# A change to a kernel

A Trainium2 kernel in raw Bass. Each change is traced through the code before it is run; then its result is given, and at the end why.

## The inputs

The reference program's inputs, by name, type and shape:

~~~text
L0_attn_x: float32 [4, 1024, 256]
L0_attn_norm_scale: float32 [256]
L0_attn_w_in: float32 [256, 1024]
L0_attn_conv_w: float32 [4, 1, 512]
L0_attn_conv_b: float32 [512]
L0_attn_A_log: float32 [512, 16]
L0_attn_D: float32 [512]
L0_attn_w_xproj: float32 [512, 48]
L0_attn_w_dt: float32 [16, 512]
L0_attn_b_dt: float32 [512]
L0_attn_w_out: float32 [512, 256]
L0_ffn_norm_weight: float32 [256]
L0_ffn_router_w: float32 [8, 256]
L0_ffn_sw1: float32 [256, 1024]
L0_ffn_sb1: float32 [1024]
L0_ffn_sw2: float32 [1024, 256]
L0_ffn_sb2: float32 [256]
L0_ffn_ew1: float32 [8, 256, 1024]
L0_ffn_eb1: float32 [8, 1024]
L0_ffn_ew2: float32 [8, 1024, 256]
L0_ffn_eb2: float32 [8, 256]
~~~

## The kernel

This version passes the check below. Parts that the changes do not touch are left out, as marked.

~~~python
from contextlib import ExitStack
import concourse.bass as bass
from concourse import mybir
ALU = mybir.AluOpType
ACT = mybir.ActivationFunctionType
F32 = mybir.dt.float32
I32 = mybir.dt.int32
U32 = mybir.dt.uint32
AX_X = mybir.AxisListType.X
ds = bass.ds
P = 128
TC = 512
NSUB = TC // P
class Chain:
    def __init__(self, eng, sem):
        self.eng, self.sem, self.before, self.n = eng, sem, 0, 0
    def start(self, before):
        self.before, self.n = before, 0
# ... lines 19 to 24 left out
def build(nc, x, norm_scale, w_in, conv_w, conv_b, A_log, D_skip, w_xproj, w_dt, b_dt, w_out,
          norm_weight, router_w, sw1, sb1, sw2, sb2, ew1, eb1, ew2, eb2, out):
    NB, L, D = x.shape
    T = NB * L
    NT = T // TC
    HALVES = L // TC
    NSUBS = T // P
    DI = w_in.shape[1] // 2
    CH = DI // P
    N = A_log.shape[1]
    R = w_dt.shape[0]
    K = conv_w.shape[0]
    DC = D // P
    E, H = eb1.shape
    HC = H // P
    O = ew2.shape[2]
    TOPK = 2
    MC = 2 * CH
# ... lines 43 to 66 left out
    with ExitStack() as whole:
        def sem(name):
            return whole.enter_context(nc.semaphore(name))
        def alloc(ctx):
            return lambda name, shape, dt=F32: ctx.enter_context(nc.sbuf_tensor(name, shape, dt))
        sb = alloc(whole)
        xall = sb("xall", [P, NSUBS, D])
        ident = sb("ident", [P, P])
# ... lines 75 to 85 left out
        psP = whole.enter_context(nc.psum_tensor("psP", [P, 2, TC], F32))
        def vec(name, i=0):
            a = vec_at[name] + i
            return vecs[:, a:a + 1]
# ... lines 90 to 100 left out
        xr = sb("xr", [P, NSUB, D])
        xnT = sb("xnT", [P, DC, TC])
        xraw = sb("xraw", [P, 2, CH, TC + K - 1])
        xs = sb("xs", [P, CH, TC])
        res = sb("res", [P, 2, CH, TC])
        delta = sb("delta", [P, 2, CH, TC])
        u = sb("u", [P, 2, CH, TC])
        spe = sb("spe", [P, CH, TC])
        spr = sb("spr", [P, CH, TC])
        proj = sb("proj", [R + 2 * N, TC])
        NX = 3
        X = sb("X", [P, NX, CH, TC])
# ... lines 113 to 171 left out
        gat = sb("gat", [P, 2, NSUB, TOPK, D])
# ... lines 173 to 175 left out
        fin = sb("fin", [P, 2, NSUB, D])
# ... lines 177 to 182 left out
        s_setup = sem("s_setup")
        s_ssq = sem("s_ssq")
        xr_ready = sem("xr_ready")
        p_full = sem("p_full")
        p_free = [sem(f"p_free{i}") for i in range(2)]
# ... lines 188 to 193 stand in the diff
        sp_link = sem("sp_link")
        delta_ready = sem("delta_ready")
        u_ready = sem("u_ready")
        bx_ready = sem("bx_ready")
        dA_ready = sem("dA_ready")
# ... lines 199 to 241 left out
        slots4_ready = sem("slots4_ready")
        gathered = [sem(f"gathered{i}") for i in range(2)]
        v4_ready = sem("v4_ready")
        sq4_ready = sem("sq4_ready")
        f_link = sem("f_link")
# ... lines 247 to 267 stand in the diff
            if not isinstance(count, int) or count > 0:
                eng.wait_ge(sem, count)
        def stage1_over(eng):
            for i in range(2):
                eng.wait_ge(p_free[i], NT * USES // 2)
        def stage3_over(eng):
            for i in range(2):
                eng.wait_ge(eo_out[i], 16 * (NBLK // 2))
# ... lines 276 to 278 left out
        SETUP = 3 + K * CH + CH + 1
        UBC = [len(range(i, N, NBC)) for i in range(NBC)]
        @block.gpsimd
        def _(pool):
            nc.gpsimd.memset(ident[:], 0.0).then_inc(s_const, 1)
            nc.gpsimd.memset(tri[:], 1.0).then_inc(s_const, 1)
            nc.gpsimd.memset(ones[:], 1.0).then_inc(s_const, 1)
            pool.wait_ge(s_const, 3)
            nc.gpsimd.affine_select(out=ident[:], in_=ident[:], compare_op=ALU.not_equal, fill=1.0, base=0,
# ... lines 288 to 304 stand in the diff
                pool.wait_ge(bc_here[n % NBC], tile_count(b, half, 16 * UBC[n % NBC], 16 * (n // NBC + 1)))
                after(pool, y_acc, tile_count(b, half, N, n - NX + 1 if n >= NX else 0))
# ... lines 307 to 320 stand in the diff
            nc.gpsimd.memset(base[:, 0, :], 0.0).then_inc(s_c2, 1)
            nc.gpsimd.iota(region[:], pattern=[[REGION, E]], base=0, channel_multiplier=0,
                           allow_small_or_imprecise_dtypes=True).then_inc(s_c2, 1)
            nc.gpsimd.iota(blk_no[:], pattern=[[1, NBLK]], base=0, channel_multiplier=0,
                           allow_small_or_imprecise_dtypes=True).then_inc(s_c2, 1)
            pool.wait_ge(s_c2, 5)
            nc.gpsimd.affine_select(out=lower[:], in_=lower[:], compare_op=ALU.is_gt, fill=0.0, base=0,
                                    pattern=[[1, E], [-1, E]], channel_multiplier=0).then_inc(s_c2, 1)
            def one_pass(k):
                pool.wait_ge(nrm_ready, k + 1)
                pool.wait_ge(slots_ready, k + 1)
                settled(pool)
                for j in range(TOPK):
                    for s in range(NSUB):
                        nc.gpsimd.indirect_dma_start(
                            out=rows_dram, out_offset=bass.IndirectOffsetOnAxis(ap=slots_now[:, j, s:s + 1], axis=0),
                            in_=nrm[:, s, :], in_offset=None).then_inc(scattered, 16)
            one_pass(0)
            with pool.Fori(1, NT) as k:
                one_pass(k)
            def gather(b, half):
                pool.wait_ge(slots4_ready, b * HALVES + (half + 1))
# ... lines 343 to 350 left out
            def one_pass(b):
                for half in range(HALVES):
                    gather(b, half)
            one_pass(0)
            with pool.Fori(1, NB) as b:
                one_pass(b)
        @block.sync
        def _(sp):
            sp.dma_start(xall[:], xt.rearrange("(t p) d -> p t d", p=P)).then_inc(s_x, 16)
            for name, src, n in vec_parts:
                sp.dma_start(vrows[vec_at[name]:vec_at[name] + n, :], src).then_inc(s_w1, 16)
            sp.dma_start(A_s[:], A_log.rearrange("(c p) n -> p c n", p=P)).then_inc(s_w1, 16)
            sp.dma_start(w_in_s[:], w_in.rearrange("(c p) n -> p c n", p=P)).then_inc(s_w1, 16)
            sp.dma_start(w_xp_s[:], w_xproj.rearrange("(c p) n -> p c n", p=P)).then_inc(s_w1, 16)
# ... lines 365 to 385 stand in the diff
            sp.dma_start(sw2_s[:], sw2.rearrange("(c p) n -> p c n", p=P)).then_inc(s_w2, 16)
            sp.dma_start(sb2_s[:], sb2.rearrange("(a n) -> a n", a=1).broadcast_to([P, O])).then_inc(s_w2, 16)
            for e in range(E):
                sp.dma_start(ew1_s[:, e], ew1[e].rearrange("(c p) n -> p c n", p=P)).then_inc(s_w3, 16)
                sp.dma_start(ew2_s[:, e], ew2[e].rearrange("(c p) n -> p c n", p=P)).then_inc(s_w3, 16)
            sp.wait_ge(s_c2, 6)
            for i in range(SPARE):
                sp.dma_start(rows_dram[E * REGION + i * P:E * REGION + (i + 1) * P, :], zero[:]).then_inc(zeroed, 16)
            sp.wait_ge(table_ready, 1)
            with sp.Fori(0, E) as e:
                row = sp.value_load(tail_row[0:1, ds(e, 1)], min_val=0, max_val=(E - 1) * REGION + T)
                sp.dma_start(rows_dram[ds(row, P), :], zero[:]).then_inc(zeroed, 16)
            sp.wait_ge(zeroed, 16 * (SPARE + E))
            sp.wait_ge(scattered, 16 * TOPK * NSUBS)
            sp.dma_start(eb2_s[:], eb2.rearrange("(a e) n -> a e n", a=1).broadcast_to([P, E, O])).then_inc(s_eb2, 16)
            def load_block(i, par):
                row = sp.value_load(block_row[0:1, ds(i, 1)], min_val=0, max_val=ROWS - P)
                sp.dma_start(xb[:, par, :], rows_dram[ds(row, P), :]).then_inc(xb_here[par], 16)
            def store_block(i, par):
                sp.wait_ge(eo_ready, i + 1)
                sp.dma_start(eo_dram[ds(i * P, P), :], eo[:, par, :]).then_inc(eo_out[par], 16)
            for i in range(2):
                load_block(i, i)
            def one_pass(t):
                for par in range(2):
                    sp.wait_ge(T_done, t * 2 + (par + 1))
                    load_block(t * 2 + (par + 2), par)
                    store_block(t * 2 + par, par)
# ... lines 414 to 418 left out
            def one_pass(b):
                for half in range(HALVES):
                    sp.wait_ge(fin_ready, b * HALVES + (half + 1))
                    sp.dma_start(ot.rearrange("(t p) d -> p t d", p=P)[:, ds(b * (HALVES * NSUB) + half * NSUB, NSUB), :],
                                 fin[:, half]).then_inc(out_done[half], 16)
            one_pass(0)
            with sp.Fori(1, NB) as b:
                one_pass(b)
            for half in range(HALVES):
                sp.wait_ge(out_done[half], 16 * NB)
        @block.scalar
        def _(act):
            act.wait_ge(s_x, 16)
            for t in range(NSUBS):
                ins = nc.scalar.activation(spe[:, 0, 0:D], xall[:, t, :], ACT.Square,
                                           accum_out=rstd1[:, t:t + 1]).then_inc(s_ssq, 1)
                act.wait_ge(s_ssq, t + 1)
            act.wait_ge(s_setup, 1)
            nc.scalar.activation(rstd1[:], rstd1[:], ACT.Sqrt).then_inc(s_ssq, 1)
            act.wait_ge(s_w1, W1_DMAS * 16)
            nc.scalar.activation(A_s[:], A_s[:], ACT.Exp).then_inc(s_ssq, 1)
# ... lines 440 to 479 stand in the diff
                v = n * CH + c
# ... lines 481 to 495 stand in the diff
                                 ACT.Copy).then_inc(rwT_ready, 1)
            def one_pass(k):
                act.wait_ge(v_ready, k * 2 + 1)
                nc.scalar.activation(sc[:, 1, :], sc[:, 0, :], ACT.Sqrt).then_inc(sq_ready, 1)
                act.wait_ge(x2_ready, k + 1)
                for s in range(NSUB):
                    nc.scalar.activation(junk[:], xall[:, k * NSUB + s, :], ACT.Square,
                                         accum_out=sc[:, 3, s:s + 1]).then_inc(ss_ready, 1)
                    act.wait_ge(ss_ready, k * NSUB + (s + 1))
                act.wait_ge(v_ready, k * 2 + 2)
                nc.scalar.activation(sc[:, 5, :], sc[:, 4, :], ACT.Sqrt).then_inc(sq_ready, 1)
                for d in range(DC):
                    act.wait_ge(tr_full, k * DC + (d + 1))
                    nc.scalar.activation(nT[:, d, :], psA[:, d, :], ACT.Copy,
                                         scale=vec("norm_weight", d)).then_inc(nT_ready, 1)
                act.wait_ge(logit_full, k + 1)
                nc.scalar.activation(prob[:], psA[:, 0, 0:NSUB * E].rearrange("p (s e) -> p s e", s=NSUB),
                                     ACT.Exp, scale=-1.0).then_inc(prob_ready, 1)
                for m in range(HC):
                    act.wait_ge(h_full, k * HC + (m + 1))
                    after(act, o_done, k * HC + max(m - 1, 0))
                    nc.scalar.activation(hT2[:, m % NH, :], psP[:, m % 2, :], ACT.Relu,
                                         bias=vec("sb1", m)).then_inc(relu_done, 1)
# ... lines 519 to 521 left out
            def scale_rows(i, par):
                act.wait_ge(T_done, i + 1)
                for d in range(DC):
                    ins = nc.scalar.activation(nTb[:, par, d, :], psP[:, 0, d * P:(d + 1) * P], ACT.Copy,
                                               scale=vec("norm_weight", d))
                ins.then_inc(nTb_ready, 1)
            def relu(i, par):
                act.wait_ge(hb_ready, i + 1)
                nc.scalar.activation(hT[:, par], hT[:, par], ACT.Relu).then_inc(hr_ready, 1)
            for i in range(2):
                scale_rows(i, i)
            def one_pass(t):
                for par in range(2):
                    relu(t * 2 + par, par)
                    scale_rows(t * 2 + (par + 2), par)
# ... lines 537 to 541 left out
            def one_pass(b):
                for half in range(HALVES):
                    act.wait_ge(v4_ready, b * HALVES + (half + 1))
                    nc.scalar.activation(scf[:, half, 1, :], scf[:, half, 0, :], ACT.Sqrt).then_inc(sq4_ready, 1)
            one_pass(0)
            with act.Fori(1, NB) as b:
                one_pass(b)
        @block.vector
        def _(dve):
            dve.wait_ge(s_ssq, NSUBS)
            nc.vector.tensor_scalar(rstd1[:], rstd1[:], 1.0 / D, 1e-5, ALU.mult, ALU.add).then_inc(s_setup, 1)
# ... lines 553 to 555 left out
            nc.vector.tensor_scalar(A_s[:], A_s[:], -1.0, None, ALU.mult).then_inc(s_setup, 1)
            dve.wait_ge(s_vecs, 1)
            for i in range(K * CH):
                nc.vector.tensor_scalar(convd[:, i, :], ident[:], vec("conv_w", i), None, ALU.mult).then_inc(s_setup, 1)
            for c in range(CH):
# ... lines 561 to 568 stand in the diff
                ins.then_inc(xr_ready, 1)
# ... lines 570 to 575 stand in the diff
                nc.vector.tensor_tensor_scan(X[:, n % NX, c, :], psA[:, c % 2, :], X[:, n % NX, c, :], start,
                                             ALU.mult, ALU.add).then_inc(scan_done, 1)
            def keep_state(b, half, n):
                dve.wait_ge(scan_done, tile_count(b, half, N * CH, (n + 1) * CH))
                nc.vector.tensor_copy(carry[:, :, n:n + 1], X[:, n % NX, :, TC - 1:TC]).then_inc(carry_done, 1)
            def output_step(b, half, n):
                dve.wait_ge(scan_done, tile_count(b, half, N * CH, (n + 1) * CH))
                if half == 0:
                    dve.wait_ge(carry_done, b * N + (n + 1))
                nc.vector.tensor_tensor(X[:, n % NX], X[:, n % NX],
                                        bc[:, n % NBC, 1:2, :].broadcast_to([P, CH, TC]),
                                        ALU.mult).then_inc(hc_ready, 1)
            def step(b, half, n):
                dve.wait_ge(bx_ready, tile_count(b, half, N, n + 1))
                if half and n == 0:
                    dve.wait_ge(carry_done, b * N + N)
                for c in range(CH):
                    scan(b, half, n, c)
                    if c == 0 and n and half == 0:
                        keep_state(b, half, n - 1)
                    if c == 1 and n:
# ... lines 597 to 626 stand in the diff
            link = Chain(dve, d_link)
            def tile2(k):
                rows = xall[:, ds(k * NSUB, NSUB), :]
                def row(s):
                    return xall[:, k * NSUB + s, :]
# ... lines 632 to 639 left out
                nc.vector.tensor_scalar(sc[:, 0, :], mv[:, :, 1], 1e-5, None, ALU.add).then_inc(v_ready, 1)
                dve.wait_ge(sq_ready, k * 2 + 1)
                link.done(nc.vector.reciprocal(sc[:, 2, :], sc[:, 1, :])).wait()
                for s in range(NSUB):
                    ins = nc.vector.tensor_scalar(row(s), row(s), mv[:, s, 0:1], sc[:, 2, s:s + 1],
                                                  ALU.subtract, ALU.mult)
                ins.then_inc(x2_ready, 1)
                dve.wait_ge(ss_ready, k * NSUB + NSUB)
                nc.vector.tensor_scalar(sc[:, 4, :], sc[:, 3, :], 1.0 / D, 1e-8, ALU.mult, ALU.add).then_inc(v_ready, 1)
# ... lines 649 to 657 left out
                link.done(nc.vector.tensor_scalar(prob[:], prob[:], 1.0, None, ALU.add)).wait()
# ... lines 659 to 663 left out
                link.done(nc.vector.tensor_tensor(cme[:], cme[:], lower[:].unsqueeze(1).broadcast_to([P, NSUB, E, E]),
                                                  ALU.mult)).wait()
                link.done(nc.vector.tensor_tensor(cmp[:], cmp[:], cme[:], ALU.add)).wait()
                link.done(nc.vector.tensor_reduce(rank[:], cmp[:], AX_X, ALU.add)).wait()
# ... lines 668 to 674 left out
                for s in range(NSUB):
                    link.done(nc.vector.tensor_tensor(base[:, s + 1, :], base[:, s, :],
                                                      psA[:, 1, (NSUB + s) * E:(NSUB + s + 1) * E], ALU.add)).wait()
                link.done(nc.vector.tensor_tensor(slot[:], base[:, 0:NSUB, :],
                                                  psA[:, 1, 0:NSUB * E].rearrange("p (s e) -> p s e", s=NSUB),
                                                  ALU.add)).wait()
# ... lines 681 to 686 left out
                link.done(nc.vector.tensor_reduce(picked[:], pick[:], AX_X, ALU.add)).wait()
                nc.vector.tensor_copy(slots_now[:], picked[:, TOPK:]).then_inc(slots_ready, 1)
                link.done(nc.vector.tensor_copy(rows_of[:, :, ds(k * NSUB, NSUB)], picked[:, TOPK:]))
                link.done(nc.vector.tensor_tensor(sc[:, 0, :], picked[:, 0], picked[:, 1], ALU.add)).wait()
                link.done(nc.vector.tensor_scalar(sc[:, 0, :], sc[:, 0, :], 1e-6, None, ALU.add)).wait()
                link.done(nc.vector.reciprocal(sc[:, 0, :], sc[:, 0, :])).wait()
                link.done(nc.vector.tensor_tensor(wts[:, :, ds(k * NSUB, NSUB)], picked[:, 0:TOPK],
                                                  sc[:, 0:1, :].broadcast_to([P, TOPK, NSUB]), ALU.mult)).wait()
                dve.wait_ge(o_done, k * HC + HC)
                nc.vector.tensor_tensor(rows, rows, psY[:, :, 0:O], ALU.add).then_inc(acc_done, 1)
            def one_pass(k):
                link.start(k * LINKS2)
                tile2(k)
                assert link.n == LINKS2, link.n
# ... lines 701 to 705 left out
            link.done(nc.vector.tensor_scalar(nblk[:], count, 1.0 / P, (P - 1) / (2.0 * P), ALU.mult, ALU.add)).wait()
# ... lines 707 to 731 left out
            link.done(nc.vector.tensor_tensor(past, past, shift[:, 2:3, :].broadcast_to(many), ALU.mult)).wait()
            link.done(nc.vector.tensor_reduce(shifts[:], past, AX_X, ALU.add)).wait()
# ... lines 734 to 742 left out
            def add_b1(i, par, e):
                dve.wait_ge(HT_done, i + 1)
                bias = vecs[:, ds(e * HC + vec_at["eb1"], HC)].unsqueeze(2).broadcast_to([P, HC, P])
                nc.vector.tensor_tensor(hT[:, par], psY[:, 0:2, :].rearrange("p a (c t) -> p (a c) t", t=P), bias,
                                        ALU.add).then_inc(hb_ready, 1)
            def add_b2(i, par, turn, e):
                dve.wait_ge(B_done, i + 1)
                after(dve, eo_out[par], turn * 16)
                nc.vector.tensor_tensor(eo[:, par, :], psP[:, 1, 0:O], eb2_s[:, e, :], ALU.add).then_inc(eo_ready, 1)
# ... lines 752 to 758 left out
            def one_pass(t):
                for par in range(2):
                    block3(t * 2 + par, par, t)
# ... lines 762 to 767 left out
            def hand_slots(b, half):
                nc.vector.tensor_copy(slots4[:, half], slots[:, :, ds(b * (HALVES * NSUB) + half * NSUB, NSUB)]).then_inc(
                    slots4_ready, 1)
            def tile4(b, half):
# ... lines 772 to 787 left out
                nc.vector.tensor_scalar(scf[:, half, 0, :], mvf[:, half, :, 1], 1e-5, None, ALU.add).then_inc(v4_ready, 1)
                dve.wait_ge(sq4_ready, b * HALVES + (half + 1))
# ... lines 790 to 796 left out
            for half in range(HALVES):
                hand_slots(0, half)
            def one_pass(b):
                link4.start(b * (HALVES * LINKS4))
                for half in range(HALVES):
                    tile4(b, half)
                    hand_slots(b + 1, half)
                assert link4.n == HALVES * LINKS4, link4.n
            one_pass(0)
            with dve.Fori(1, NB - 1) as b:
                one_pass(b)
            link4.start((NB - 1) * (HALVES * LINKS4))
            for half in range(HALVES):
                tile4(NB - 1, half)
        @block.tensor
        def _(pe):
            pe.wait_ge(s_const, 5)
# ... lines 814 to 842 stand in the diff
                    ins = nc.tensor.matmul(dst, convd[:, j * CH + c, :], xraw[:, half, c, j:j + TC],
# ... lines 844 to 861 stand in the diff
                    nc.tensor.matmul(psY[:, c, :], skipd[:, c, :], xs[:, c, :], start=True, stop=False)
            def add_state(b, half, n):
                pe.wait_ge(hc_ready, tile_count(b, half, N, n + 1))
                for c in range(CH):
                    ins = nc.tensor.matmul(psY[:, c, :], ident[:], X[:, n % NX, c, :],
                                           start=False, stop=(n == N - 1))
                ins.then_inc(y_acc, 1)
# ... lines 869 to 898 stand in the diff
                ins = nc.tensor.transpose(psA[:, 0, d * E:(d + 1) * E], rw[:, d * P:(d + 1) * P], ident[0:E, 0:E])
            ins.then_inc(rwT_full, 1)
            pe.wait_ge(rwT_ready, 1)
            def up(k, m):
                after(pe, relu_done, k * HC + max(m - 1, 0))
                for d in range(DC):
                    ins = nc.tensor.matmul(psP[:, m % 2, :], sw1_s[:, d, m * P:(m + 1) * P], nT[:, d, :],
                                           start=(d == 0), stop=(d == DC - 1))
                ins.then_inc(h_full, 1)
            def down(k, m):
                pe.wait_ge(relu_done, k * HC + (m + 1))
                if m == 0:
                    after(pe, acc_done, k)
                for s in range(NSUB):
                    ins = nc.tensor.matmul(psY[:, s, 0:O], hT2[:, m % NH, s * P:(s + 1) * P], sw2_s[:, m, :],
                                           start=(m == 0), stop=(m == HC - 1))
                ins.then_inc(o_done, 1)
            def positions(k):
# ... lines 917 to 921 left out
            def one_pass(k):
                pe.wait_ge(nrm_ready, k + 1)
                after(pe, slots_ready, k)
                for d in range(DC):
                    for s in range(NSUB):
                        ins = nc.tensor.transpose(psA[:, d, s * P:(s + 1) * P], nrm[:, s, d * P:(d + 1) * P], ident[:])
                    ins.then_inc(tr_full, 1)
                pe.wait_ge(nT_ready, k * DC + DC)
                for s in range(NSUB):
                    for d in range(DC):
                        ins = nc.tensor.matmul(psA[:, 0, s * E:(s + 1) * E], nT[:, d, s * P:(s + 1) * P], rwT[:, d, :],
                                               start=(d == 0), stop=(d == DC - 1))
                ins.then_inc(logit_full, 1)
                for m in range(HC):
                    up(k, m)
                    if m == HC // 2:
                        positions(k)
                    if m:
                        down(k, m - 1)
                down(k, HC - 1)
# ... lines 942 to 979 left out
            def one_pass(t):
                for par in range(2):
                    i = t * 2 + par
                    hidden_T(i, par)
                    expert_up(i + 1, 1 - par)
                    expert_down(i, par)
                    rows_T(i + 2, par, t + 1)
# ... lines 987 to 1012 left out
~~~

## The check

Each version is built for the chip and then run in the instruction-level simulator with its race detector on. The run must end, and the outputs must be finite and agree with the reference within bounds. A version can fail by a data race, a semaphore race, a deadlock, NaN or inf, wrong values, a read of memory that it has not written, or a refusal by the build. The simulator fills memory that was never written with NaN and refuses most reads of bytes that still belong to an earlier tile.

## Change 1, to the kernel above

~~~diff
--- before.py
+++ after.py
@@ -188,6 +188,9 @@
         xraw_ready = sem("xraw_ready")
         bcw_done = sem("bcw_done")
         bc_here = [sem(f"bc_here{i}") for i in range(NBC)]
+        xs_ready = sem("xs_ready")
+        res_ready = sem("res_ready")
+        r_ready = sem("r_ready")
         e_ready = sem("e_ready")
         l_ready = sem("l_ready")
         t1_ready = sem("t1_ready")
@@ -247,21 +250,31 @@
         fin_ready = sem("fin_ready")
         out_done = [sem(f"out_done{i}") for i in range(2)]
         block = whole.enter_context(nc.Block())
-        P_T, P_I, P_C, P_X, P_D, P_O = 0, DC, DC + MC, DC + MC + CH, DC + MC + CH + 1, DC + MC + 2 * CH + 1
-        USES = P_O + 2
+        ORDER = ([("T", d) for d in range(DC)] + [("I", m) for m in range(CH)] + [("C", c) for c in range(CH)]
+                 + [("I", CH), ("X", 0)] + [("D", c) for c in range(CH)]
+                 + [("I", m) for m in range(CH + 1, MC)] + [("O", 0), ("O", 1)])
+        USES = len(ORDER)
         assert USES % 2 == 1
-        def bank_of(half, pos):
-            return (half * USES + pos) % 2
-        def uses_before(b, half, pos):
-            return b * USES + (half * USES + pos) // 2
+        def place(half, use):
+            return half * USES + ORDER.index(use)
+        def skipped(b, half, use):
+            return 0 if isinstance(b, int) and b == 0 and half == 0 and use[0] != "O" else 1
+        def bank_of(half, use):
+            return place(half, use) % 2
+        def uses_before(b, half, use):
+            return b * USES + (place(half, use) // 2 - skipped(b, half, use))
         def tile_count(b, half, per, add=0):
             return b * (2 * per) + (half * per + add)
-        def pwait(eng, b, half, pos):
-            eng.wait_ge(p_full, tile_count(b, half, USES, pos + 1))
-            return psP[:, bank_of(half, pos), :]
-        def evacuated(eng, b, half, *positions):
-            for pos in positions:
-                eng.wait_ge(p_free[bank_of(half, pos)], uses_before(b, half, pos) + 1)
+        def pwait(eng, b, half, use):
+            eng.wait_ge(p_full, b * (2 * USES) + (place(half, use) + 1 - 2 * skipped(b, half, use)))
+            return psP[:, bank_of(half, use), :]
+        def evacuated(eng, b, half, *uses):
+            for use in uses:
+                eng.wait_ge(p_free[bank_of(half, use)], uses_before(b, half, use) + 1)
+        def following(b, half):
+            return (b, 1) if half == 0 else (b + 1, 0)
+        def previous(b, half):
+            return (b, 0) if half == 1 else (b - 1, 1)
         def settled(eng):
             eng.sem_inc(s_passed, 1)
         def after(eng, sem, count):
@@ -288,17 +301,16 @@
                                     pattern=[[-1, P]], channel_multiplier=1).then_inc(s_const, 1)
             nc.gpsimd.affine_select(out=tri[:], in_=tri[:], compare_op=ALU.is_gt, fill=0.0, base=0,
                                     pattern=[[1, P]], channel_multiplier=-1).then_inc(s_const, 1)
+            def correct(b, half):
+                pool.wait_ge(t1_ready, tile_count(b, half, 1, 1))
+                nc.gpsimd.tensor_tensor(spe[:], spe[:], delta[:, half], ALU.subtract).then_inc(sp_link, 1)
             def softplus_sum(b, half):
-                dl, uu = delta[:, half], u[:, half]
-                pool.wait_ge(t1_ready, tile_count(b, half, 1, 1))
-                pool.wait_ge(l_ready, tile_count(b, half, 1, 1))
-                nc.gpsimd.tensor_tensor(spe[:], spe[:], dl, ALU.subtract).then_inc(sp_link, 1)
-                nc.gpsimd.tensor_tensor(spr[:], spr[:], uu, ALU.add).then_inc(sp_link, 1)
-                pool.wait_ge(sp_link, tile_count(b, half, 2, 2))
-                nc.gpsimd.tensor_tensor(dl, spr[:], spe[:], ALU.add).then_inc(delta_ready, 1)
+                pool.wait_ge(sp_link, tile_count(b, half, 1, 1))
+                pool.wait_ge(r_ready, tile_count(b, half, 1, 1))
+                nc.gpsimd.tensor_tensor(delta[:, half], spr[:], spe[:], ALU.add).then_inc(delta_ready, 1)
+            def input_scale(b, half):
                 pool.wait_ge(delta_ready, tile_count(b, half, 1, 1))
-                evacuated(pool, b, half, P_C + CH - 2, P_C + CH - 1)
-                nc.gpsimd.tensor_tensor(uu, dl, xs[:], ALU.mult).then_inc(u_ready, 1)
+                nc.gpsimd.tensor_tensor(u[:, half], delta[:, half], xs[:], ALU.mult).then_inc(u_ready, 1)
             def input_step(b, half, n):
                 if n == 0:
                     pool.wait_ge(u_ready, tile_count(b, half, 1, 1))
@@ -307,14 +319,21 @@
                 nc.gpsimd.tensor_tensor(X[:, n % NX], u[:, half],
                                         bc[:, n % NBC, 0:1, :].broadcast_to([P, CH, TC]),
                                         ALU.mult).then_inc(bx_ready, 1)
-            def one_pass(b):
+            def period(b, half, first=False, last=False):
+                for n in range(N):
+                    input_step(b, half, n)
+                if not last:
+                    for stage in (correct, softplus_sum, input_scale):
+                        stage(*following(b, half))
+            for stage in (correct, softplus_sum, input_scale):
+                stage(0, 0)
+            period(0, 0, first=True)
+            period(0, 1)
+            with pool.Fori(1, NB - 1) as b:
                 for half in range(HALVES):
-                    softplus_sum(b, half)
-                    for n in range(N):
-                        input_step(b, half, n)
-            one_pass(0)
-            with pool.Fori(1, NB) as b:
-                one_pass(b)
+                    period(b, half)
+            period(NB - 1, 0)
+            period(NB - 1, 1, last=True)
             stage1_over(pool)
             nc.gpsimd.memset(lower[:], 1.0).then_inc(s_c2, 1)
             nc.gpsimd.memset(zero[:], 0.0).then_inc(s_c2, 1)
@@ -365,21 +384,26 @@
             sp.dma_start(w_dt_s[:], w_dt).then_inc(s_w1, 16)
             sp.dma_start(w_out_s[:], w_out.rearrange("(c p) n -> p c n", p=P)).then_inc(s_w1, 16)
             def store_bc(b, half):
-                evacuated(sp, b, half, P_X)
+                evacuated(sp, b, half, ("X", 0))
                 sp.dma_start(bc_dram[half], proj[R:R + 2 * N, :]).then_inc(bcw_done, 16)
-                sp.wait_ge(bcw_done, tile_count(b, half, 16, 16))
             def load_bc(b, half, n):
                 after(sp, hc_ready, tile_count(b, half, N, n - NBC + 1 if n >= NBC else 0))
                 src = bc_dram[half].rearrange("(w n) t -> n w t", w=2)[n:n + 1]
                 sp.dma_start(bc[:, n % NBC], src.broadcast_to([P, 2, TC])).then_inc(bc_here[n % NBC], 16)
-            def one_pass(b):
+            def period(b, half, first=False, last=False):
+                sp.wait_ge(bcw_done, tile_count(b, half, 16, 16))
+                for n in range(N):
+                    load_bc(b, half, n)
+                    if n == 10 and not last:
+                        store_bc(*following(b, half))
+            store_bc(0, 0)
+            period(0, 0, first=True)
+            period(0, 1)
+            with sp.Fori(1, NB - 1) as b:
                 for half in range(HALVES):
-                    store_bc(b, half)
-                    for n in range(N):
-                        load_bc(b, half, n)
-            one_pass(0)
-            with sp.Fori(1, NB) as b:
-                one_pass(b)
+                    period(b, half)
+            period(NB - 1, 0)
+            period(NB - 1, 1, last=True)
             stage1_over(sp)
             sp.dma_start(rw[:], router_w).then_inc(s_w2, 16)
             sp.dma_start(sw1_s[:], sw1.rearrange("(c p) n -> p c n", p=P)).then_inc(s_w2, 16)
@@ -440,40 +464,56 @@
             act.wait_ge(s_vecT, 1)
             nc.scalar.activation(vecs[:], psP[:, 0, 0:NV], ACT.Copy).then_inc(s_vecs, 1)
             act.wait_ge(s_vecs, 1)
-            def prep(b, half):
-                for d in range(DC):
-                    src = pwait(act, b, half, P_T + d)
-                    nc.scalar.activation(xnT[:, d, :], src, ACT.Copy, scale=vec("norm_scale", d)).then_inc(
-                        p_free[bank_of(half, P_T + d)], 1)
-                for m in range(CH):
-                    src = pwait(act, b, half, P_I + m)
-                    nc.scalar.activation(xraw[:, half, m, K - 1:], src, ACT.Copy).then_inc(
-                        p_free[bank_of(half, P_I + m)], 1)
+            def read(b, half, use, out_, func, rows=P, **kw):
+                src = pwait(act, b, half, use)[0:rows, :]
+                nc.scalar.activation(out_, src, func, **kw).then_inc(p_free[bank_of(half, use)], 1)
+            def read_rows(b, half, d):
+                read(b, half, ("T", d), xnT[:, d, :], ACT.Copy, scale=vec("norm_scale", d))
+            def read_in(b, half, m):
+                if m < CH:
+                    read(b, half, ("I", m), xraw[:, half, m, K - 1:], ACT.Copy)
+                else:
+                    read(b, half, ("I", m), res[:, half, m - CH, :], ACT.Copy)
+            def halo(b, half):
                 if half == 1:
-                    evacuated(act, b, 1, P_I + CH - 2, P_I + CH - 1)
+                    evacuated(act, b, 1, ("I", CH - 2), ("I", CH - 1))
                     nc.scalar.activation(xraw[:, 1, :, 0:K - 1], xraw[:, 0, :, TC:TC + K - 1],
                                          ACT.Copy).then_inc(xraw_ready, 1)
-                for m in range(CH):
-                    src = pwait(act, b, half, P_I + CH + m)
-                    nc.scalar.activation(res[:, half, m, :], src, ACT.Silu).then_inc(
-                        p_free[bank_of(half, P_I + CH + m)], 1)
-                after(act, u_ready, tile_count(b, half, 1, 0))
-                for c in range(CH):
-                    src = pwait(act, b, half, P_C + c)
-                    nc.scalar.activation(xs[:, c, :], src, ACT.Silu, bias=vec("conv_b", c)).then_inc(
-                        p_free[bank_of(half, P_C + c)], 1)
-                src = pwait(act, b, half, P_X)
-                nc.scalar.activation(proj[:], src[0:R + 2 * N, :], ACT.Copy).then_inc(
-                    p_free[bank_of(half, P_X)], 1)
-                for c in range(CH):
-                    src = pwait(act, b, half, P_D + c)
-                    nc.scalar.activation(spe[:, c, :], src, ACT.Abs, bias=vec("b_dt", c))
-                    nc.scalar.activation(spr[:, c, :], src, ACT.Relu, bias=vec("b_dt", c)).then_inc(
-                        p_free[bank_of(half, P_D + c)], 1)
-                evacuated(act, b, half, P_D + CH - 2, P_D + CH - 1)
+            def read_conv(b, half, c):
+                if c == 0:
+                    after(act, u_ready, tile_count(b, half, 1, 0))
+                read(b, half, ("C", c), xs[:, c, :], ACT.Identity, bias=vec("conv_b", c))
+            def silu_xs(b, half):
+                evacuated(act, b, half, ("C", CH - 2), ("C", CH - 1))
+                nc.scalar.activation(xs[:], xs[:], ACT.Silu).then_inc(xs_ready, 1)
+            def silu_gate(b, half):
+                evacuated(act, b, half, ("I", MC - 2), ("I", MC - 1))
+                nc.scalar.activation(res[:, half], res[:, half], ACT.Silu).then_inc(res_ready, 1)
+            def read_proj(b, half):
+                read(b, half, ("X", 0), proj[:], ACT.Copy, rows=R + 2 * N)
+            def read_dt(b, half, c):
+                src = pwait(act, b, half, ("D", c))
+                nc.scalar.activation(spe[:, c, :], src, ACT.Abs, bias=vec("b_dt", c))
+                read(b, half, ("D", c), spr[:, c, :], ACT.Relu, bias=vec("b_dt", c))
+            def exp_ln(b, half):
+                evacuated(act, b, half, ("D", CH - 2), ("D", CH - 1))
                 nc.scalar.activation(spe[:], spe[:], ACT.Exp, scale=-1.0).then_inc(e_ready, 1)
                 act.wait_ge(e_ready, tile_count(b, half, 1, 1))
                 nc.scalar.activation(u[:, half], spe[:], ACT.Ln, bias=1.0).then_inc(l_ready, 1)
+            ACT_PARTS = {(1, 1): [(read_rows, 0)], (1, 3): [(read_rows, 1)],
+                         (2, 1): [(read_in, 0)], (2, 3): [(read_in, 1)],
+                         (3, 1): [(read_in, 2)], (3, 3): [(read_in, 3), (halo,)],
+                         (4, 3): [(read_conv, 0)], (5, 3): [(read_conv, 1)], (6, 3): [(read_conv, 2)],
+                         (7, 3): [(read_conv, 3), (silu_xs,)],
+                         (8, 3): [(read_in, 4)],
+                         (9, 3): [(read_proj,)],
+                         (10, 1): [(read_dt, 0)], (10, 3): [(read_dt, 1)],
+                         (11, 1): [(read_dt, 2)], (11, 3): [(read_dt, 3), (exp_ln,)],
+                         (12, 3): [(read_in, 5)], (13, 3): [(read_in, 6)],
+                         (14, 3): [(read_in, 7), (silu_gate,)]}
+            def prep_part(at, b, half):
+                for part, *which in ACT_PARTS.get(at, ()):
+                    part(b, half, *which)
             def decay(b, half, n, c):
                 if n == 0 and c == 0:
                     act.wait_ge(delta_ready, tile_count(b, half, 1, 1))
@@ -481,15 +521,21 @@
                 after(act, scan_done, tile_count(b, half, N * CH, v - 1 if v >= 2 else 0))
                 nc.scalar.activation(psA[:, c % 2, :], delta[:, half, c, :], ACT.Exp,
                                      scale=A_s[:, c, n:n + 1]).then_inc(dA_ready, 1)
-            def one_pass(b):
+            def period(b, half, first=False, last=False):
+                for n in range(N):
+                    for c in range(CH):
+                        decay(b, half, n, c)
+                        if not last:
+                            prep_part((n, c), *following(b, half))
+            for at in sorted(ACT_PARTS):
+                prep_part(at, 0, 0)
+            period(0, 0, first=True)
+            period(0, 1)
+            with act.Fori(1, NB - 1) as b:
                 for half in range(HALVES):
-                    prep(b, half)
-                    for n in range(N):
-                        for c in range(CH):
-                            decay(b, half, n, c)
-            one_pass(0)
-            with act.Fori(1, NB) as b:
-                one_pass(b)
+                    period(b, half)
+            period(NB - 1, 0)
+            period(NB - 1, 1, last=True)
             stage1_over(act)
             act.wait_ge(rwT_full, 1)
             nc.scalar.activation(rwT[:], psA[:, 0, 0:DC * E].rearrange("p (c e) -> p c e", c=DC),
@@ -561,8 +607,10 @@
                 nc.vector.tensor_scalar(skipd[:, c, :], ident[:], vec("D", c), None, ALU.mult).then_inc(s_setup, 1)
             nc.vector.memset(xraw[:, 0, :, 0:K - 1], 0.0).then_inc(s_setup, 1)
             dve.wait_ge(s_setup, SETUP)
-            def norm_rows(b, half, k):
-                after(dve, p_full, tile_count(b, half, USES, 0))
+            def norm_rows(b, half, before=None):
+                k = b * HALVES + half
+                if before:
+                    pwait(dve, *before, ("T", DC - 1))
                 for s in range(NSUB):
                     ins = nc.vector.tensor_scalar(xr[:, s, :], xall[:, k * NSUB + s, :],
                                                   rstd1[:, ds(k * NSUB + s, 1)], None, ALU.mult)
@@ -570,6 +618,9 @@
             def one_plus_e(b, half):
                 dve.wait_ge(e_ready, tile_count(b, half, 1, 1))
                 nc.vector.tensor_scalar(delta[:, half], spe[:], 1.0, -1.0, ALU.add, ALU.add).then_inc(t1_ready, 1)
+            def relu_plus_ln(b, half):
+                dve.wait_ge(l_ready, tile_count(b, half, 1, 1))
+                nc.vector.tensor_tensor(spr[:], spr[:], u[:, half], ALU.add).then_inc(r_ready, 1)
             def scan(b, half, n, c):
                 dve.wait_ge(dA_ready, tile_count(b, half, N * CH, n * CH + c + 1))
                 start = carry[:, c, n:n + 1] if half else 0.0
@@ -597,30 +648,42 @@
                         output_step(b, half, n - 1)
             def gate(b, half):
                 dve.wait_ge(y_acc, tile_count(b, half, N, N))
-                evacuated(dve, b, half, P_I + MC - 2, P_I + MC - 1)
+                dve.wait_ge(res_ready, tile_count(b, half, 1, 1))
                 nc.vector.tensor_tensor(res[:, half], psY[:], res[:, half], ALU.mult).then_inc(z_done, 1)
-            def residual(b, half, k):
+            def residual(b, half):
+                k = b * HALVES + half
                 for j in range(2):
-                    src = pwait(dve, b, half, P_O + j).rearrange("p (s d) -> p s d", s=2)
+                    src = pwait(dve, b, half, ("O", j)).rearrange("p (s d) -> p s d", s=2)
                     rows = xall[:, ds(k * NSUB + 2 * j, 2), :]
                     nc.vector.scalar_tensor_tensor(out=rows, in0=rows, scalar=2.0, in1=src,
                                                    op0=ALU.mult, op1=ALU.add).then_inc(
-                        p_free[bank_of(half, P_O + j)], 1)
-            def one_pass(b):
+                        p_free[bank_of(half, ("O", j))], 1)
+            def period(b, half, first=False, last=False):
+                if not last:
+                    norm_rows(*following(b, half), before=(b, half))
+                for n in range(N):
+                    step(b, half, n)
+                    if n == 2 and not first:
+                        residual(*previous(b, half))
+                    if n == 12 and not last:
+                        one_plus_e(*following(b, half))
+                    if n == 13 and not last:
+                        relu_plus_ln(*following(b, half))
+                if half == 0:
+                    keep_state(b, half, N - 1)
+                output_step(b, half, N - 1)
+                gate(b, half)
+            norm_rows(0, 0)
+            one_plus_e(0, 0)
+            relu_plus_ln(0, 0)
+            period(0, 0, first=True)
+            period(0, 1)
+            with dve.Fori(1, NB - 1) as b:
                 for half in range(HALVES):
-                    k = b * HALVES + half
-                    norm_rows(b, half, k)
-                    one_plus_e(b, half)
-                    for n in range(N):
-                        step(b, half, n)
-                    if half == 0:
-                        keep_state(b, half, N - 1)
-                    output_step(b, half, N - 1)
-                    gate(b, half)
-                    residual(b, half, k)
-            one_pass(0)
-            with dve.Fori(1, NB) as b:
-                one_pass(b)
+                    period(b, half)
+            period(NB - 1, 0)
+            period(NB - 1, 1, last=True)
+            residual(NB - 1, 1)
             stage1_over(dve)
             dve.wait_ge(s_c2, 6)
             dve.wait_ge(s_w2, 4 * 16)
@@ -814,29 +877,28 @@
             pe.wait_ge(s_w1, W1_DMAS * 16)
             nc.tensor.transpose(psP[0:P, 0, 0:NV], vrows[0:NV, :], ident[0:NV, 0:NV]).then_inc(s_vecT, 1)
             pe.wait_ge(s_setup, SETUP)
-            def fill(b, half, pos):
-                i = bank_of(half, pos)
-                after(pe, p_free[i], uses_before(b, half, pos))
+            def fill(b, half, use):
+                i = bank_of(half, use)
+                after(pe, p_free[i], uses_before(b, half, use))
                 return psP[:, i, :]
-            def transposes(b, half):
+            def transposes(b, half, d):
                 pe.wait_ge(xr_ready, tile_count(b, half, 1, 1))
-                for d in range(DC):
-                    dst = fill(b, half, P_T + d)
-                    for s in range(NSUB):
-                        ins = nc.tensor.transpose(dst[:, s * P:(s + 1) * P], xr[:, s, d * P:(d + 1) * P], ident[:])
-                    ins.then_inc(p_full, 1)
+                dst = fill(b, half, ("T", d))
+                for s in range(NSUB):
+                    ins = nc.tensor.transpose(dst[:, s * P:(s + 1) * P], xr[:, s, d * P:(d + 1) * P], ident[:])
+                ins.then_inc(p_full, 1)
             def in_proj(b, half, m):
-                dst = fill(b, half, P_I + m)
+                dst = fill(b, half, ("I", m))
                 if m == 0:
-                    evacuated(pe, b, half, P_T, P_T + 1)
+                    evacuated(pe, b, half, ("T", 0), ("T", 1))
                 for d in range(DC):
                     ins = nc.tensor.matmul(dst, w_in_s[:, d, m * P:(m + 1) * P], xnT[:, d, :],
                                            start=(d == 0), stop=(d == DC - 1))
                 ins.then_inc(p_full, 1)
             def conv(b, half, c):
-                dst = fill(b, half, P_C + c)
+                dst = fill(b, half, ("C", c))
                 if c == 0:
-                    evacuated(pe, b, half, P_I + CH - 2, P_I + CH - 1)
+                    evacuated(pe, b, half, ("I", CH - 2), ("I", CH - 1))
                 if half == 1 and c == 0:
                     pe.wait_ge(xraw_ready, b + 1)
                 for j in range(K):
@@ -844,18 +906,26 @@
                                            start=(j == 0), stop=(j == K - 1))
                 ins.then_inc(p_full, 1)
             def x_proj(b, half):
-                dst = fill(b, half, P_X)
-                evacuated(pe, b, half, P_C + CH - 2, P_C + CH - 1)
+                dst = fill(b, half, ("X", 0))
+                pe.wait_ge(xs_ready, tile_count(b, half, 1, 1))
                 for c in range(CH):
                     ins = nc.tensor.matmul(dst[0:R + 2 * N, :], w_xp_s[:, c, :], xs[:, c, :],
                                            start=(c == 0), stop=(c == CH - 1))
                 ins.then_inc(p_full, 1)
             def dt_proj(b, half, c):
-                dst = fill(b, half, P_D + c)
+                dst = fill(b, half, ("D", c))
                 if c == 0:
-                    evacuated(pe, b, half, P_X)
+                    evacuated(pe, b, half, ("X", 0))
                 nc.tensor.matmul(dst, w_dt_s[:, c * P:(c + 1) * P], proj[0:R, :],
                                  start=True, stop=True).then_inc(p_full, 1)
+            PE_PARTS = {0: [(transposes, 0), (transposes, 1)], 1: [(in_proj, 0), (in_proj, 1)],
+                        2: [(in_proj, 2), (in_proj, 3)], 3: [(conv, 0)], 4: [(conv, 1)], 5: [(conv, 2)],
+                        6: [(conv, 3)], 7: [(in_proj, 4)], 8: [(x_proj,)], 9: [(dt_proj, 0), (dt_proj, 1)],
+                        10: [(dt_proj, 2), (dt_proj, 3)], 11: [(in_proj, 5)], 12: [(in_proj, 6)],
+                        13: [(in_proj, 7)]}
+            def prep_part(n, b, half):
+                for part, *which in PE_PARTS.get(n, ()):
+                    part(b, half, *which)
             def skip(b, half):
                 after(pe, z_done, tile_count(b, half, 1, 0))
                 for c in range(CH):
@@ -869,30 +939,31 @@
             def out_proj(b, half):
                 pe.wait_ge(z_done, tile_count(b, half, 1, 1))
                 for j in range(2):
-                    dst = fill(b, half, P_O + j)
+                    dst = fill(b, half, ("O", j))
                     for i in range(2):
                         s = 2 * j + i
                         for c in range(CH):
                             ins = nc.tensor.matmul(dst[:, i * D:(i + 1) * D], res[:, half, c, s * P:(s + 1) * P],
                                                    w_out_s[:, c, :], start=(c == 0), stop=(c == CH - 1))
                     ins.then_inc(p_full, 1)
-            def one_pass(b):
+            def period(b, half, first=False, last=False):
+                skip(b, half)
+                if not first:
+                    out_proj(*previous(b, half))
+                for n in range(N):
+                    if not last:
+                        prep_part(n, *following(b, half))
+                    add_state(b, half, n)
+            for n in sorted(PE_PARTS):
+                prep_part(n, 0, 0)
+            period(0, 0, first=True)
+            period(0, 1)
+            with pe.Fori(1, NB - 1) as b:
                 for half in range(HALVES):
-                    transposes(b, half)
-                    for m in range(MC):
-                        in_proj(b, half, m)
-                    for c in range(CH):
-                        conv(b, half, c)
-                    x_proj(b, half)
-                    for c in range(CH):
-                        dt_proj(b, half, c)
-                    skip(b, half)
-                    for n in range(N):
-                        add_state(b, half, n)
-                    out_proj(b, half)
-            one_pass(0)
-            with pe.Fori(1, NB) as b:
-                one_pass(b)
+                    period(b, half)
+            period(NB - 1, 0)
+            period(NB - 1, 1, last=True)
+            out_proj(NB - 1, 1)
             stage1_over(pe)
             pe.wait_ge(s_w2, 4 * 16)
             for d in range(DC):
~~~

### Trace

1. The diff, hunk by hunk.
- Semaphores `xs_ready`, `res_ready`, `r_ready` are added.
- The integer positions `P_T`..`P_O` become a list `ORDER`; `place`, `skipped`, `bank_of`, `uses_before`, `pwait` and `evacuated` compute psP banks and the counts of `p_full` and `p_free`.
- Pool: softplus is split into `correct`, `softplus_sum`, `input_scale` (spe, spr, delta, u), run for the following tile after each period's input steps.
- SP: `store_bc` for the following tile goes after load 10.
- ACT: psP reads are spread among the decays by `ACT_PARTS`; Silu on xs and res is done in place.
- DVE: `norm_rows` for the next tile opens a period, `residual(previous)` follows step 2, `one_plus_e` step 12, `relu_plus_ln` step 13.
- PE: `out_proj(previous)` follows `skip`; `PE_PARTS` spreads the preparation over n.

2. The constants. Two transposes mean DC = 2; conv 0..3 and in_proj 0..7 mean CH = 4 and MC = 8. `ORDER` is T0 T1 I0-3 C0-3 I4 X D0-3 I5-7 O0 O1, at indices 0..20, so `USES` = 21, which is odd as asserted. Preparation is 19 uses and out_proj is 2.

3. Fill order on PE: prep(0,0) takes positions 0..18, and `period(0, 0, first=True)` has no out_proj and fills prep(0,1) at 19..37. `period(0, 1)` issues out_proj(0,0) at 38 and 39, then prep(1,0) from 40. For prep the formula agrees: T0 of (0,1) is place 21 less 2 = 19, and T0 of (1,0) is 42 - 2 = 40.

4. Does the formula suit O? For (0,0), `("O", 0)` has place 19 and `skipped` 1, so `pwait` asks p_full >= 18, while O0 is the 39th increment. The wait is 21 short. The bank is 19 % 2 = 1 for O0 and 0 for O1, the reverse of positions 38 and 39; writer and reader use the same function, so the swap itself is consistent. The short count is a fault if `residual` is reached; its place in time is taken up in step 8.

5. Can prep(0,0), run alone, stall? PE goes through its parts in key order and ACT through `sorted(ACT_PARTS)`: T0, T1, I0-3 with halo, C0-3 with silu_xs, I4, X, D0-3 with exp_ln, I5-7 with silu_gate. That is the fill order. x_proj waits `xs_ready` >= 1, which ACT raises before it reads I4, so nothing is circular. DVE's `one_plus_e` and `relu_plus_ln` follow e_ready and l_ready; Pool's three stages follow t1_ready, r_ready and delta_ready. Each has its producer ahead of it.

6. Period (0,0) with prep(0,1). T0 is in bank 21 % 2 = 1, and `uses_before` is 10 - 1 = 9; prep(0,0) used bank 1 nine times (odd indices 1..17), all read. PE at n = 1 waits for T1's evacuation by ACT at (1,3), then does add_state 1. Pool's input_step 3 needs y_acc >= 1, given at n = 0. At n = 3, conv 0 waits for I3 from ACT (3,3); scan 3 needs only y_acc 1, so ACT gets there. At n = 8, x_proj waits for ACT (7,3); at n = 9, D1 waits for X from (9,3); input 9 needs y_acc 7, already given at n = 6. At n = 13, I7 waits for I5, read at (12,3). ACT reads I7 at (14,3). This period moves on every printed wait, and gate(0,0) raises z_done to 1.

7. Buffers rewritten in that period. ACT (10,1) writes spe while Pool read it in `softplus_sum` of the earlier tile: `act.wait_ge(delta_ready, ...)` at decay (0,0) closes that. u of the following half is rewritten by Ln, read by DVE, then rewritten by `input_scale`, which comes after `r_ready`. xr is rewritten after `pwait(dve, *before, ("T", DC - 1))`: for before = (0,0) that is p_full >= 2, the count of T1, so the transposes have finished.

8. Period (0,1), the first with out_proj and residual. PE passes z_done >= 1. O0's fill asks p_free[1] >= 8, long met. Could it overwrite I7 of (0,1), also in bank 1? ACT waits for I6 and I7 evacuation in `silu_gate` before decay (15,0), and z_done depends on scan 15, so I7 has been read. PE writes O0 and O1, then reaches `transposes(1,0,0)`.

9. T0 of (1,0): bank 0, `uses_before` = 21 + (0 - 1) = 20. How many p_free[0] increments exist? prep(0,0) gives the even indices 0..18, ten. prep(0,1) has place 21 + idx, so bank 0 takes the odd indices 1..17, nine. Total 19. The twentieth is O1 of (0,0), raised only by DVE's `residual(0,0)`, which also raises p_free[1] for O0.

10. When does DVE run it? `if n == 2 and not first: residual(*previous(b, half))` stands after `step(b, half, 2)`, so after scans n = 1 and n = 2 of period (0,1). `scan` waits `dA_ready` at tile_count + n * CH + c + 1; beyond the period's base N * CH, n = 1, c = 2 needs 7.

11. What does ACT supply? In period (0,1) it issues decay (0,0..3), (1,0), (1,1), six dA increments, then `prep_part((1, 1), 1, 0)`, that is `read_rows` d = 0. `pwait` asks p_full >= 42 + 0 + 1 - 2 = 41. p_full is 38 after the two preps and 40 after O0 and O1. The 41st is T0 of (1,0), which PE has not issued.

12. The circle: ACT at (1,1) waits for T0; PE waits p_free[0] >= 20 before T0; DVE must pass scan (1,2), which needs the seventh decay, before residual; ACT issues that decay only after its T0 read. ScalarE and VectorE queues are strict FIFO, as the Trainium skill states in its PSUM page, so nothing behind the blocked wait overtakes it. No other printed line raises p_free[0]: ACT's increments sit in `read`, all of prep(0,0) and prep(0,1) are counted, and the next is this T0.

13. Does the short p_full count of step 4 free anything? It would let residual start early, but DVE never reaches that line, so its possible race with PE's O writes is not met. Period (0,0) escapes since `first=True` drops out_proj and residual, and T0 there needs only nine evacuations.

14. Other places, briefly: Pool and SP in period (0,1) run ahead and then wait on y_acc and hc_ready, which breaks no link of the circle. The Silu passes on xs and res read and write SBUF on ScalarE, which is legal.

15. Weighing: the stall at decay (1,1) of period (0,1) holds on every schedule, before the under-counted residual wait can act. The forecast is a deadlock among ACT, PE and DVE.

Verdict before the run: it deadlocks (chance of passing: 3 in 100).

### Result

The version failed with a data race.

~~~text
RaceCondition: Single-core race (core 0)
WRITE(spe) without proper synchronization with prior op READ(spe) which is Activation instruction #58, but this WRITE is only synchronized with Activation instructions through #57.
Prior Instruction I-1356 : ACT Activation wait:S[e_ready]>=1 out=[dt.float32@u_set:[[4096, 128], [1, 2048]]] in=[dt.float32@spe_set:[[2048, 128], [1, 2048]], 1, 1, 0] func=ActivationFunctionType.Ln  update:S[l_ready]++1
Current Instruction I-61 :  PL TensorTensor wait:S[t1_ready]>=1 out=[dt.float32@spe_set:[[2048, 128], [1, 2048]]] in=[dt.float32@spe_set:[[2048, 128], [1, 2048]], dt.float32@delta_set:[[4096, 128], [1, 2048]]] op=AluOpType.subtract  update:S[sp_link]++1
~~~

## Trying a fix

Ln (I-1356, Activation #58) reads `spe` and raises `l_ready`. Pool's subtract (I-61) overwrites `spe` after `t1_ready` >= 1, which reaches ACT only through `e_ready`, raised by the Exp: hence #57. The change dropped `l_ready` from `correct`; `r_ready` is waited only afterwards. Restoring it before the subtract orders Ln's read. Steps 4 and 9 to 12 show slips behind this. O of tile k is filled after prep(k+1), at 21k+38, but counted at 21k+17; only the final O, at 42*NB-2, has no preparation ahead. T0 needs `residual`, which must therefore precede ACT's part (1, 1): only n == 0 does. `place` gains `USES` for O, and `skipped` becomes 0, 2, or `USES` for the last O.

~~~diff
--- before.py
+++ after.py
@@ -257,15 +257,19 @@
         assert USES % 2 == 1
         def place(half, use):
-            return half * USES + ORDER.index(use)
+            return (half + (use[0] == "O")) * USES + ORDER.index(use)
         def skipped(b, half, use):
-            return 0 if isinstance(b, int) and b == 0 and half == 0 and use[0] != "O" else 1
+            if not isinstance(b, int):
+                return 2
+            if use[0] == "O":
+                return USES if (b, half) == (NB - 1, 1) else 2
+            return 0 if (b, half) == (0, 0) else 2
         def bank_of(half, use):
             return place(half, use) % 2
         def uses_before(b, half, use):
-            return b * USES + (place(half, use) // 2 - skipped(b, half, use))
+            return b * USES + (place(half, use) - skipped(b, half, use)) // 2
         def tile_count(b, half, per, add=0):
             return b * (2 * per) + (half * per + add)
         def pwait(eng, b, half, use):
-            eng.wait_ge(p_full, b * (2 * USES) + (place(half, use) + 1 - 2 * skipped(b, half, use)))
+            eng.wait_ge(p_full, b * (2 * USES) + (place(half, use) + 1 - skipped(b, half, use)))
             return psP[:, bank_of(half, use), :]
         def evacuated(eng, b, half, *uses):
@@ -304,4 +308,5 @@
             def correct(b, half):
                 pool.wait_ge(t1_ready, tile_count(b, half, 1, 1))
+                pool.wait_ge(l_ready, tile_count(b, half, 1, 1))
                 nc.gpsimd.tensor_tensor(spe[:], spe[:], delta[:, half], ALU.subtract).then_inc(sp_link, 1)
             def softplus_sum(b, half):
@@ -664,5 +669,5 @@
                 for n in range(N):
                     step(b, half, n)
-                    if n == 2 and not first:
+                    if n == 0 and not first:
                         residual(*previous(b, half))
                     if n == 12 and not last:
~~~

Pool now waits for Ln, which ACT issues right after Exp, so no circle arises. For (0,0), O0 and O1 wait for `p_full` 39 and 40; the final pair waits for 42*NB-1 and 42*NB. Both banks total 21*NB evacuations. After step 0 only four decays are needed, all ahead of ACT's (1, 1). The final pair uses bank 1 then bank 0, each free at 21*NB-1. The main risk is an unseen buffer race or a left-out line. Chance of passing: 80 in 100.

The patched version passed the check.

The run confirms the patched version as a whole; no run tested the `l_ready` wait, the O counts or the move of `residual` alone, and it was not run on a chip. The patch cures the race by ordering the write after its reader. It gives up the overlap of `correct` with `Ln`, and the place of `residual` after step 2.

## Why change 1 failed

The deciding rule comes from code and message: a write must come after every read of the values that it replaces, and a wait proves completion only through the instruction that raised the semaphore. The Trainium skill's overview adds that engines run in parallel and order only through semaphores. Before the change, `pool.wait_ge(l_ready, ...)` stood ahead of the subtract in `softplus_sum`.

The counts and the circle follow a second rule: a count must cover the increment that is waited for, by its position in the order of issue, without asking for one that depends on the waiter, and a reader that frees a bank must not stand behind work that cannot go on until that bank is refilled. No run showed either fault. Before the change `out_proj` and `residual` closed their own tile, so counts and order agreed.

A chip is exposed to the race too: `Ln` may read already corrected elements and give wrong logarithms. Whether timing makes it happen is not run.

The trace in hindsight. Step 7 went wrong. It tested `spe` only for ACT's rewrite at (10,1) against Pool's earlier reads, and never Pool's own in-place write against `Ln`. Step 5 had checked that each stage has a producer, not that each overwritten buffer's readers have finished. The deleted `pool.wait_ge(l_ready, ...)` in `softplus_sum`, set against `correct`'s single wait, showed it.

Step 15 put the stall before the short residual wait, which holds, but its forecast of a deadlock named the wrong failure: the race lies in the prologue, before period (0,1).

The circle of steps 8 to 12 recounts correctly (19 increments of `p_free[0]` against 20, the seventh decay behind T0), but no run showed it. The patched version lacks it: `if n == 0 and not first` puts residual after scans that need only four decays. Step 4's short count is also gone: the new `place` gives O0 of (0,0) 40 and `skipped` gives 2, hence p_full >= 39, its true position.

To carry over. When a change splits a stage and moves a wait to a later part, check every write left in the earlier part against all reads of the values that it replaces, not only against the producer it still waits for.
